# Second aided tile per round in layer 2: the SP queue fetches one source-row tile that the Pool gather used to fetch

A Trainium2 kernel in raw Bass, reviewed for correctness before it was run.

## The reference

~~~python
import numpy as np
import jax
import jax.numpy as jnp
def _softmax(x, axis=-1):
    return jax.nn.softmax(x, axis=axis)
def _gelu(x):
    return jax.nn.gelu(x, approximate=True)
def _silu(x):
    return jax.nn.silu(x)
def _sigmoid(x):
    return jax.nn.sigmoid(x)
def _layernorm(x, axis=-1, eps=1e-05):
    m = jnp.mean(x, axis=axis, keepdims=True)
    v = jnp.var(x, axis=axis, keepdims=True)
    return (x - m) / jnp.sqrt(v + eps)
def _scatter_add(tgt, idx, src, axis=0):
    return tgt.at[idx].add(src)
def _segment_sum(src, seg, n):
    return jax.ops.segment_sum(src, seg, n)
kernel_name = 'mk_gnn_resnorm_d1_gnn_r8_2c6a2f'
def setup_inputs(seed: int=0):
    np.random.seed(seed)
    _w = jnp.asarray
    def _rec_inputs():
        import jax
        import jax.numpy as jnp
        _gk = jax.random.key(seed)
        x = -0.000202 + 1 * jax.random.normal(jax.random.fold_in(_gk, 1), (6250, 128), jnp.float32)
        _s = jax.random.randint(jax.random.fold_in(_gk, 2), (50000,), 0, 6250, jnp.int32)
        _d = jax.random.randint(jax.random.fold_in(_gk, 3), (50000,), 0, 6250, jnp.int32)
        _loop = jnp.arange(6250, dtype=jnp.int32)
        src = jnp.concatenate([_s, _d, _loop])
        dst = jnp.concatenate([_d, _s, _loop])
        _o = jnp.argsort(dst, stable=True)
        src = src[_o]
        dst = dst[_o]
        edge_attr_128 = -8.16379e-05 + 0.999858 * jax.random.normal(jax.random.fold_in(_gk, 12), (106250, 128), jnp.float32)
        return (x, src, dst, edge_attr_128)
    x, src, dst, edge_attr_128 = _rec_inputs()
    def _L0_gnn_setup():
        import jax, jax.numpy as jnp
        import numpy as np
        N = 6250
        E = 100000
        D = 128
        def _egat_conv(x, e, src, dst, W_ni, W_nj, W_fij, W_node, attn):
            f = (x @ W_ni.T)[src] + (x @ W_nj.T)[dst] + e @ W_fij.T
            f = jax.nn.leaky_relu(f, negative_slope=0.2)
            score = f @ attn
            m = jax.ops.segment_max(score, dst, num_segments=N)
            a = jnp.exp(score - m[dst])
            denom = jax.ops.segment_sum(a, dst, num_segments=N)
            a = a / denom[dst]
            h = x @ W_node.T
            h_out = jax.ops.segment_sum(h[src] * a[:, None], dst, num_segments=N)
            return (h_out, f)
        if __name__ == '__main__':
            out = reference(**setup_inputs())
            print(out.shape, out.dtype)
        key = jax.random.key(seed)
        ks = jax.random.split(key, 14)
        stdv = 1.0 / np.sqrt(D)
        u = lambda k, shape: jax.random.uniform(k, shape, jnp.float32, -stdv, stdv)
        inp = {'node_feats': jax.random.normal(ks[0], (N, D), jnp.float32), 'edge_feats': jax.random.normal(ks[1], (E, D), jnp.float32), 'src': jax.random.randint(ks[2], (E,), 0, N), 'dst': jax.random.randint(ks[3], (E,), 0, N), 'W1_ni': u(ks[4], (D, D)), 'W1_nj': u(ks[5], (D, D)), 'W1_fij': u(ks[6], (D, D)), 'W1_node': u(ks[7], (D, D)), 'attn1': u(ks[8], (D,)), 'W2_ni': u(ks[9], (D, D)), 'W2_nj': u(ks[10], (D, D)), 'W2_fij': u(ks[11], (D, D)), 'W2_node': u(ks[12], (D, D)), 'attn2': u(ks[13], (D,))}
        return inp
    _L0_gnn_all = _L0_gnn_setup()
    _L0_gnn_in = {k: v for k, v in _L0_gnn_all.items() if k in ('W1_ni', 'W1_nj', 'W1_fij', 'W1_node', 'attn1', 'W2_ni', 'W2_nj', 'W2_fij', 'W2_node', 'attn2')}
    del _L0_gnn_all
    return {'x': x, 'src': src, 'dst': dst, 'edge_attr_128': edge_attr_128, 'L0_gnn_W1_ni': _L0_gnn_in['W1_ni'], 'L0_gnn_W1_nj': _L0_gnn_in['W1_nj'], 'L0_gnn_W1_fij': _L0_gnn_in['W1_fij'], 'L0_gnn_W1_node': _L0_gnn_in['W1_node'], 'L0_gnn_attn1': _L0_gnn_in['attn1'], 'L0_gnn_W2_ni': _L0_gnn_in['W2_ni'], 'L0_gnn_W2_nj': _L0_gnn_in['W2_nj'], 'L0_gnn_W2_fij': _L0_gnn_in['W2_fij'], 'L0_gnn_W2_node': _L0_gnn_in['W2_node'], 'L0_gnn_attn2': _L0_gnn_in['attn2']}
def reference(x, src, dst, edge_attr_128, L0_gnn_W1_ni, L0_gnn_W1_nj, L0_gnn_W1_fij, L0_gnn_W1_node, L0_gnn_attn1, L0_gnn_W2_ni, L0_gnn_W2_nj, L0_gnn_W2_fij, L0_gnn_W2_node, L0_gnn_attn2):
    import jax
    import jax.numpy as jnp
    def _L0_gnn_ref(node_feats, edge_feats, src, dst, W1_ni, W1_nj, W1_fij, W1_node, attn1, W2_ni, W2_nj, W2_fij, W2_node, attn2):
        import jax, jax.numpy as jnp
        import numpy as np
        N = 6250
        E = 100000
        D = 128
        def _egat_conv(x, e, src, dst, W_ni, W_nj, W_fij, W_node, attn):
            f = (x @ W_ni.T)[src] + (x @ W_nj.T)[dst] + e @ W_fij.T
            f = jax.nn.leaky_relu(f, negative_slope=0.2)
            score = f @ attn
            m = jax.ops.segment_max(score, dst, num_segments=N)
            a = jnp.exp(score - m[dst])
            denom = jax.ops.segment_sum(a, dst, num_segments=N)
            a = a / denom[dst]
            h = x @ W_node.T
            h_out = jax.ops.segment_sum(h[src] * a[:, None], dst, num_segments=N)
            return (h_out, f)
        if __name__ == '__main__':
            out = reference(**setup_inputs())
            print(out.shape, out.dtype)
        h0, h1 = _egat_conv(node_feats, edge_feats, src, dst, W1_ni, W1_nj, W1_fij, W1_node, attn1)
        h0 = jax.nn.relu(h0) + node_feats
        h1 = jax.nn.relu(h1) + edge_feats
        h0b, _ = _egat_conv(h0, h1, src, dst, W2_ni, W2_nj, W2_fij, W2_node, attn2)
        return h0b + node_feats
    x = _layernorm(x + _L0_gnn_ref(x, edge_attr_128, src, dst, L0_gnn_W1_ni, L0_gnn_W1_nj, L0_gnn_W1_fij, L0_gnn_W1_node, L0_gnn_attn1, L0_gnn_W2_ni, L0_gnn_W2_nj, L0_gnn_W2_fij, L0_gnn_W2_node, L0_gnn_attn2), axis=-1)
    return x
_drawn_inputs = setup_inputs
def setup_inputs(seed=0):
    import zlib
    import numpy as np
    out = dict(_drawn_inputs(seed))
    spreads = {}
    factors = {'edge_attr_128': 3.312,
     'L0_gnn_W1_ni': 7.857,
     'L0_gnn_W1_nj': 8.0,
     'L0_gnn_W1_fij': 8.0,
     'L0_gnn_W1_node': 6.513,
     'L0_gnn_attn1': 8.0,
     'L0_gnn_W2_ni': 3.373,
     'L0_gnn_W2_nj': 7.436,
     'L0_gnn_W2_fij': 3.044}
    for name, (base, spread) in spreads.items():
        noise = np.random.default_rng([zlib.crc32(name.encode()), seed]).standard_normal(out[name].shape)
        drawn = base * np.exp(spread * noise) if base else spread * noise
        out[name] = jnp.asarray(drawn.astype(out[name].dtype))
    for name, factor in factors.items():
        out[name] = (out[name] * factor).astype(out[name].dtype)
    return out
~~~

## The kernel before

This version passed the check below.

Parts that the change does not touch are left out, as marked.

~~~python
import concourse.bass as bass
from concourse import mybir
from contextlib import ExitStack
N, E, D = 6250, 106250, 128
P = 128
TG = 4
GC = 8
GS = 4
WIN = 42
TC = TG * GC
W = TG * P
CH = -(-E // (TC * P))
NT = CH * TC
NG = CH * GC
NS = -(-(N + P) // W)
NP = NS * W
XB = 3
BIG = 1e38
SLOPE = 0.2
EPS = 1e-5
LAG = GC + 5
NB = 121
LEAD = 56
TAIL = 256
FILL = {0: 1, 1: 2, 2: 5, 3: 3, 4: 2, 5: 1}
CHAIN_FILL = {1: {2: 3, 3: 1}, 2: {2: 3, 3: 2, 4: 1}}
SORTED = "dst lies in [0, N], its padding at N"
EARLY = CH - 2
READY = EARLY * 2 * NB - LEAD
SPEC = 20
AT_END = 8
FAR = 14
LATER = (EARLY + 1) * 2 * NB - LEAD
SINGLE = [(u,) for u in range(FAR)]
PAIRS = [(u, u + 1) for u in range(FAR, SPEC, 2)]
NEAR = SINGLE + PAIRS
NEAR_AT = {j - 1: (j,) for j in range(2, len(NEAR))}
NEAR_AT[0] = (0, 1)
TILES = -(-E // P)
SHORT = NT - TILES
AIDED = (CH - XB) // XB
AID_AT = 2 * XB - 1
IN_RANGE = "src lies in [0, N)"
ROWS_AT = [5, 7, 5, 6, 7, 6, 6, 7]
def first_row(turn, g):
    before = 0 if turn == 0 else ROWS_AT[GC - 1] + (turn - 1) * sum(ROWS_AT)
    at = before + (0 if turn == 0 else sum(ROWS_AT[0:g]))
    return at, max(0, min(ROWS_AT[g], P - at))
class Layer:
    def __init__(self, sem, gathered, n, edges_in, proj, table, h1_out):
        self.n = n
        self.edges_in, self.proj = edges_in, proj
        self.table, self.h1_out = table, h1_out
        self.loaded = [sem(f"loaded{n}_{g}") for g in range(GS)]
        self.gathered = gathered
        self.uses_before = [(n - 1) * ((CH + XB - 1 - b) // XB) for b in range(XB)]
        self.dst_in = sem(f"dst_in{n}")
        self.xt_made = sem(f"xt_made{n}") if h1_out is not None else None
        self.xt_copied = sem(f"xt_copied{n}") if h1_out is not None else None
        self.gap_made = sem(f"gap_made{n}") if h1_out is not None else None
        self.onehot_made = sem(f"onehot_made{n}")
        self.z_made = sem(f"z_made{n}")
# ... lines 63 to 72 left out
        self.a_made = sem(f"a_made{n}")
        self.num_made = sem(f"num_made{n}")
        self.num_added = sem(f"num_added{n}")
        self.dve_step = sem(f"dve_step{n}")
        self.slab_in = sem(f"slab_in{n}")
        self.sum_made = sem(f"sum_made{n}")
        self.h_made = sem(f"h_made{n}")
        self.proj_made = sem(f"proj_made{n}") if h1_out is not None else None
        self.rows_made = sem(f"rows_made{n}")
        self.rows_copied = sem(f"rows_copied{n}") if h1_out is not None else None
        self.high = sem(f"high{n}") if h1_out is not None else None
        self.rest = sem(f"rest{n}") if h1_out is not None else None
        self.middle = sem(f"middle{n}") if h1_out is not None else None
        self.low = sem(f"low{n}") if h1_out is not None else None
        self.var_made = sem(f"var_made{n}") if h1_out is None else None
        self.std_made = sem(f"std_made{n}") if h1_out is None else None
        self.norm_made = sem(f"norm_made{n}") if h1_out is None else None
        self.out_made = sem(f"out_made{n}") if h1_out is None else None
        self.ni_copied = sem(f"ni_copied{n}") if h1_out is not None else None
        self.slab_stored = sem(f"slab_stored{n}")
        self.line_in = sem(f"line_in{n}") if h1_out is None else None
        self.rows_in = sem(f"rows_in{n}") if h1_out is None else None
        self.aided_in = sem(f"aided_in{n}") if h1_out is None else None
        self.proj_stored = sem(f"proj_stored{n}") if h1_out is not None else None
class Parts:
    def __init__(self, sem, name):
        self.high = sem(f"{name}_high")
        self.rest = sem(f"{name}_rest")
        self.middle = sem(f"{name}_middle")
        self.low = sem(f"{name}_low")
        self.stored = [sem(f"{name}_stored{q}") for q in range(4)]
class Steps:
    def __init__(self, eng, sem):
        self.eng, self.sem, self.base, self.k = eng, sem, 0, 0
    def __call__(self, ins):
        self.k += 1
        ins.then_inc(self.sem, 1)
        self.eng.wait_ge(self.sem, self.base + self.k)
def lead(layer, n):
    if layer == 1:
        return max(4, 14 - (n - XB * GC) // 6) if n >= XB * GC else None
    return (4 if n >= 5 * GC else GC) if n >= GC else None
def slab_at(k):
    if isinstance(k, int) and k == 0:
        return 0, (2 * NB - LEAD) // 2
    if isinstance(k, int) and k == CH - 1:
        return N - TAIL, TAIL // 2
    return k * (2 * NB) - LEAD, NB
def groups_of(table, s, otherwise):
    return [m for m in table.get(s - NG, otherwise) if 0 <= m < NG]
def masked(s):
    twos = {-4: [NG - 16], -3: [NG - 15, NG - 14], -2: [NG - 13, NG - 12], -1: [NG - 11, NG - 10],
            0: [NG - 9], 1: [], 2: [], 3: [], 4: [NG - 8, NG - 7]}
    return groups_of(twos, s, [s - LAG + 1 if s < NG else s - LAG + 2])
def summed(s):
    ends = {-3: [NG - 16], -2: [NG - 15, NG - 14], -1: [NG - 13], 0: [NG - 12, NG - 11], 1: [NG - 10], 2: [NG - 9],
            3: [], 4: []}
    return groups_of(ends, s, [s - LAG])
def added(s):
    return summed(s - 1)
def slab_slots(n, c):
    return {CH - 1: (5, 5), CH: (3, 4) if n == 1 else (4, 6)}.get(c, (6, 7))
def above(eng, sem, value):
    if not isinstance(value, int) or value > 0:
        eng.wait_ge(sem, value)
def program(nc, eT, xT, xrows, idxC, idxR, idxE, dstT, dstC, dst8, ends, w_fij1, w_ni1, w_nj1, w_node1, attn1,
            w_fij2, w_ni2, w_nj2, w_node2, attn2, out):
    f32, bf16, i32 = mybir.dt.float32, mybir.dt.bfloat16, mybir.dt.int32
    ALU, ACT = mybir.AluOpType, mybir.ActivationFunctionType
    DVE_, SP_, ACT_ = mybir.EngineType.DVE, mybir.EngineType.SP, mybir.EngineType.Activation
    proj = [nc.dram_tensor(f"proj{n}", [NP, 3 * D], bf16, kind="Internal").ap() for n in (1, 2)]
    x_table = nc.dram_tensor("x_table", [NP, 2 * D], f32, kind="Internal").ap()
    h0_table = nc.dram_tensor("h0_table", [NP, 2 * D], f32, kind="Internal").ap()
    h1T = nc.dram_tensor("h1T", [NG, P, W], f32, kind="Internal").ap()
    relrow = nc.dram_tensor("relrow", [NG, W], bf16, kind="Internal").ap()
    relrow_g = nc.dram_tensor("relrow_g", [NG, W], bf16, kind="Internal").ap()
    ctx = ExitStack()
    with ctx:
        def sb(name, shape, dt=f32):
            return ctx.enter_context(nc.sbuf_tensor(name, shape, dt))
        def pb(name):
            return ctx.enter_context(nc.psum_tensor(name, [P, W], f32))
        def sem(name):
            return ctx.enter_context(nc.semaphore(name))
# ... lines 157 to 167 left out
        FIJ, NI, NJ, NODE = 0, 1, 2, 3
        dst_rows = sb("dst_rows", [TC, P], i32)
        rel_col = sb("rel_col", [P, NT], bf16)
        fits = sb("fits", [1, 4], i32)
        span = sb("span", [1, NG])
        widest = sb("widest", [1, 1])
        base_row = sb("base_row", [1, NT], i32)
        group_row = sb("group_row", [1, NG], i32)
        part_row = sb("part_row", [1, NG], i32)
        cont = sb("cont", [1, NT + 1], bf16)
        keepA = sb("keepA", [1, NT + 1], bf16)
        keepE = sb("keepE", [1, NT + 1], bf16)
        penC = sb("penC", [1, NT + 1], bf16)
        penA = sb("penA", [1, NT + 1], bf16)
        penE = sb("penE", [1, NT + 1], bf16)
        edge_in = [sb(f"edge_in{g}", [P, W]) for g in range(GS)]
        window = [sb(f"window{g}", [P, 3 * TG, P], bf16) for g in range(GS // 2)]
        stage = sb("stage", [P, 2 * P])
        line = sb("line", [1, P], i32)
        rel_bc = [sb(f"rel_bc{g}", [P, W], bf16) for g in range(GS)]
        xsrc = [sb(f"xsrc{b}", [P, TC, 2 * P]) for b in range(XB)]
        node_of = sb("node_of", [P, 4], i32)
        missing = sb("missing", [P, SPEC], i32)
        idx_slot = [sb(f"idx_slot{b}", [P, TC], i32) for b in range(XB)]
        onehot = [sb(f"onehot{s}", [P, W], bf16) for s in range(2)]
        zc = [sb(f"zc{s}", [P, W]) for s in range(2)]
        h1 = [sb(f"h1_{s}", [P, W]) for s in range(GS)]
        fT = [sb(f"fT{s}", [P, W]) for s in range(2)]
        amat = [sb(f"amat{s}", [P, TG, P]) for s in range(4)]
        numT = sb("numT", [P, NP])
        score_sb = sb("score_sb", [TC, P])
        keep = sb("keep", [TC, P + 1])
        pen = sb("pen", [TC, P + 1])
        isF = sb("isF", [TC, P])
        isL = sb("isL", [TC, P])
# ... lines 203 to 253 left out
        pair = [ctx.enter_context(nc.psum_tensor(f"pair{s}", [P, 2 * W], f32)) for s in range(2)]
# ... lines 255 to 258 left out
        END_F, END_B = bSM[0:1, 128:128 + TC], bSM[0:1, 160:160 + TC]
        CD = bSM[0:TC, 192:194]
        SEND_F, SEND_B = bSM[0:1, 224:224 + TC], bSM[0:1, 256:256 + TC]
        SCD = bSM[0:TC, 288:290]
        ACOL, TCOL, CCOL = bSM[:, 320:320 + TC], bSM[:, 352:352 + TC], bSM[:, 384:385]
# ... lines 264 to 315 left out
        def back(m, q, t, by):
            return m - by, (q - by) % 2, (q - by) % 4, t if q >= by else t - 1
        def act_parts(act, made, parts, table, m, q, t, lag):
            if reached(m, lag) and not (isinstance(m, int) and m >= NS + lag):
                k, s, u, w = back(m, q, t, lag)
# ... lines 321 to 345 left out
        def _(sp):
            sp.dma_start(idx_slot[0][:, :], idxC[0, :, :]).then_inc(idx_in[0], 16)
            sp.dma_start(dst8_t[:, :, :], dst8).then_inc(rel8_in, 16)
            sp.dma_start(base_all[:, :], ends[0:1, :].partition_broadcast(P)).then_inc(graph_in, 16)
            sp.dma_start(dst_col[:, :], dstT).then_inc(graph_in, 16)
            sp.dma_start(base_row[:, :], ends[0:1, :]).then_inc(graph_in, 16)
            sp.dma_start(last_row[:, :], ends[1:2, :]).then_inc(graph_in, 16)
            sp.dma_start(idx_slot[1][:, :], idxC[1, :, :]).then_inc(idx_in[1], 16)
            sp.dma_start(idx_slot[2][:, :], idxC[2, :, :]).then_inc(idx_in[2], 16)
            def slab_in(arrived, used):
                def body(m, s, q, t):
                    above(sp, used, m - 3)
                    sp.dma_start(slab[q], xT[:, bass.ds(m * W, W)]).then_inc(arrived[q], 16)
                return body
            def ni_out(m, q):
# ... lines 361 to 375 left out
            def slab_load(L, k):
                at, nb = slab_at(k)
                if L.n == 2 and isinstance(k, int) and k == 0:
                    sp.wait_ge(L1.h_made, CH)
                above(sp, L.h_made, k)
                sp.sem_inc(sp_passed, 1)
                sp.dma_start(xslab[:, 0:2 * nb], xT[:, bass.ds(at, 2 * nb)]).then_inc(L.slab_in, 16)
            def load_edges(L, n, q, narrow):
                sp.dma_start(edge_in[q][:, :], L.edges_in[bass.ds(n, 1), :, :].rearrange(
                    "o p w -> (o p) w")).then_inc(L.loaded[q], 16)
                sp.dma_start(rel_bc[q][:, :], (relrow_g if narrow else relrow)[bass.ds(n, 1), :].partition_broadcast(P)
                             ).then_inc(L.loaded[q], 16)
            def load_layer(L, narrow):
                def first_nodes(row, at, count, most):
                    _, first = nc.values_load_multi_w_load_instructions(
                        row[0:1, bass.ds(at, count)], engines=(SP_,), min_val=0, max_val=most,
                        skip_runtime_bounds_check_because=SORTED)
                    return first
                def chunk(c, idx_to):
                    if narrow:
                        first = first_nodes(part_row, c * GC, GC, 3 * N)
                    for g in range(GC):
                        n, q = c * GC + g, g % GS
                        if narrow and g == 5 and not (isinstance(c, int) and c < 2):
                            slab_load(L, c - 2)
                        above(sp, L.z_made, n - (GS - 1))
                        if g == GS - 1 and idx_to is not None:
                            sp.dma_start(idx_slot[idx_to][:, :], idxC[bass.ds(c + 2, 1), :, :].rearrange(
                                "o p t -> (o p) t")).then_inc(idx_in[idx_to], 16)
                        if g == GC - 2:
                            if isinstance(c, int) and c == 0:
                                if L.n == 2:
                                    sp.wait_ge(L1.soft_dve, CH * 6)
                            else:
                                sp.wait_ge(L.soft_dve, (c - 1) * 6 + 1)
                            sp.dma_start(dst_rows[:, :], dstC[bass.ds(c, 1), :, :].rearrange("o t p -> (o t) p")
                                         ).then_inc(L.dst_in, 16)
                        if L.h1_out is not None:
                            above(sp, L.h1_made, n - (GS - 1))
                        if not (L.n == 2 and isinstance(c, int) and n < GS):
                            load_edges(L, n, q, narrow)
                        if narrow:
                            sp.dma_start(window[q % 2][:, q // 2, :], L.proj.rearrange("n (h d) -> (n h) d", h=3)[
                                bass.ds(first[g], P), :]).then_inc(L.loaded[q], 16)
                        else:
                            first = first_nodes(base_row, n * TG, TG, N)
                            above(sp, L.z_made, n - 1)
                            sp.sem_inc(sp_passed, 1)
                            for i in range(TG):
                                sp.dma_start(window[q % 2][:, 3 * i:3 * i + 3, :].rearrange("p h d -> p (h d)"),
                                             L.proj[bass.ds(first[i], P), :]).then_inc(L.loaded[q], 16)
                        if L.h1_out is not None and not (isinstance(c, int) and n < GS):
                            store_h1(L, n - GS, q)
                return chunk
            def store_h1(L, n, q):
                sp.wait_ge(L.h1_made, n + 1)
                sp.dma_start(L.h1_out[bass.ds(n, 1), :, :].rearrange("o p w -> (o p) w"), h1[q][:, :]
                             ).then_inc(L.h1_stored[q], 16)
            def layer(L, narrow):
                chunk = load_layer(L, narrow)
                for c in range(XB):
                    chunk(c, (c + 2) % XB if c > 0 else None)
                turns = 0 if narrow else (CH - 2 - XB) // XB
                if not narrow:
                    with sp.Fori(0, turns) as j:
                        for b in range(XB):
                            chunk(j * XB + (XB + b), (b + 2) % XB)
                for c in range(XB + turns * XB, CH):
                    chunk(c, (c + 2) % XB if c + 2 < CH else None)
                if L.n == 1:
                    sp.wait_ge(L.z_made, EARLY * GC)
                    sp.dma_start(idx_slot[XB - 1][:, :], idxC[XB - 1, :, :]).then_inc(idx_in[XB - 1], 16)
                if narrow:
                    slab_load(L, CH - 2)
                if L.n == 1:
                    sp.wait_ge(L.z_made, NG)
                    for c in range(XB - 1):
                        sp.dma_start(idx_slot[c][:, :], idxC[c, :, :]).then_inc(idx_in[c], 16)
                    for n in range(NG - GS, NG):
                        store_h1(L, n, n % GS)
                    for q in range(GS):
                        sp.wait_ge(L.h1_stored[q], 16 * (NG // GS))
                    sp.wait_ge(L.num_made, EARLY * GC)
                    for part, at in zip(near_idx, (0, 2 * AT_END * P)):
                        count = min(2 * AT_END * P, SPEC * P - at)
                        sp.dma_start(part[:, 0:count], idxE[0:1, at:at + count].partition_broadcast(P)
                                     ).then_inc(near_idx_in, 16)
                    if narrow:
                        sp.wait_ge(L.slab_stored, 16 * EARLY)
                    for n in range(GS):
                        load_edges(L2, n, n, narrow)
# ... lines 467 to 486 left out
            sp.wait_ge(pad_copied, 16)
            sp.wait_ge(L1.proj_stored, 16 * CH)
            either(L2)
            sp.wait_ge(L2.slab_stored, 16 * CH)
        @block.gpsimd
        def _(pool):
# ... lines 493 to 501 left out
            def layer(L):
                def follow(n, i):
# ... lines 504 to 511 left out
                    if i == 2:
                        if m - LAG + 1 <= 0:
                            return
                        pool.wait_ge(L.num_made, m - LAG + 1)
                    if i == 3:
                        pool.wait_ge(L.edges_summed, m + 2)
                    pool.sem_inc(pool_passed, 1)
                def chunk(c, b, again, rounds):
                    x_only = L.n == 1 and isinstance(c, int) and c < 2
                    table, width = (xrows, P) if x_only else (L.table, 2 * P)
                    pool.wait_ge(idx_in[b], (rounds + (L.uses_before[b] + 1)) * 16)
                    pool.sem_inc(pool_passed, 1)
                    for g in range(GC):
                        if L.n == 2 and isinstance(c, int) and c == XB - 1:
                            if g < SPEC // TG:
                                continue
                            if g * TG == TC - AT_END:
                                pool.wait_ge(near_made, 2 * AT_END)
                        if again:
                            pool.wait_ge(L.num_made, (c - XB) * GC + g + 1)
                            pool.sem_inc(pool_passed, 1)
                        ends = isinstance(c, int) and c == CH - 1 and g == GC - 1
                        aided = L.n == 2 and XB <= c < XB + AIDED * XB and b == AID_AT % XB and g == GC - 1
                        for i in range(g * TG, g * TG + TG - (SHORT if ends else aided)):
                            follow(c * GC + g, i - g * TG)
                            pool.indirect_dma_start(
                                xsrc[b][:, i, 0:width], None, table,
                                bass.IndirectOffsetOnAxis(ap=idx_slot[b][:, i:i + 1], axis=0)
                            ).then_inc(L.gathered[b][g], 16)
                for c in range(XB):
                    if L.n == 1 and c == 2:
                        pool.wait_ge(x_copied, 32)
                        for q in range(4):
                            pool.wait_ge(p_ni_stored[q], 16 * slot_uses[q])
                    if L.n == 1 and c == 2:
                        pool.wait_ge(p_made, NS)
                        for q in range(4):
                            pool.wait_ge(p_parts.stored[q], 16 * slot_uses[q])
                    chunk(c, c, False, 0)
                for c in range(XB, CH):
                    chunk(c, c % XB, True, c // XB)
            def gather_early():
                b = XB - 1
                pool.wait_ge(idx_in[b], (L2.uses_before[b] + 1) * 16)
                pool.wait_ge(L1.num_made, EARLY * GC)
                pool.wait_ge(L1.slab_stored, 16 * EARLY)
                for i in range(SPEC):
                    ready = READY if i < FAR else LATER
                    if i == FAR:
                        pool.wait_ge(L1.slab_stored, 16 * (EARLY + 1))
                    pool.indirect_dma_start(
                        xsrc[b][:, i, :], None, h0_table[0:ready, :],
# ... lines 564 to 566 left out
            gather_early()
            pool.wait_ge(L1.slab_stored, 16 * CH)
            layer(L2)
        @block.scalar
        def _(act):
            for k, w in enumerate(consts):
                act.dma_start(wts[:, k, :], w).then_inc(const_in, 16)
            act.dma_start(attn[:, 0:1], attn1).then_inc(const_in, 16)
            act.dma_start(attn[:, 1:2], attn2).then_inc(const_in, 16)
            even = N // P * P
            act.dma_start(x_table[0:even, 0:D], xrows[0:even, :]).then_inc(x_copied, 16)
            act.dma_start(x_table[even:N, 0:D], xrows[even:N, :]).then_inc(x_copied, 16)
            def project(m, s, q, t):
                act_parts(act, p_made, p_parts, proj[0], m, q, t, 0)
# ... lines 581 to 588 left out
            def slab_copies(L, k):
# ... lines 590 to 598 left out
                act.wait_ge(L.proj_made, k + 1)
                nc.scalar.copy(rows[0:nb, :, P:2 * P], products[:, :, 0, :]).then_inc(L.ni_copied, 1)
                if isinstance(k, int) and k >= EARLY - 1:
                    slab_rows(L, k)
# ... lines 603 to 620 left out
            def slab_rows(L, k):
                at, nb = slab_at(k)
                act.wait_ge(L.ni_copied, k + 1)
                act.dma_start(h0_table[bass.ds(at, 2 * nb), :].rearrange("(b p) d -> p b d", p=nb),
                              slab_tile(k)[0:nb, :, :]).then_inc(L.slab_stored, 16)
            def slab_store(L, k):
                at, nb = slab_at(k)
                rows = lambda t: t[bass.ds(at, 2 * nb), :].rearrange("(b p) d -> p b d", p=nb)
                if L.n == 2:
                    act.wait_ge(L.out_made, k + 1)
                    act.dma_start(rows(out), nrows[0:nb, :, 0:P]).then_inc(L.slab_stored, 16)
                    return
                if not (isinstance(k, int) and k >= EARLY - 1):
# ... lines 634 to 637 left out
            def layer(L, narrow):
                def slot(c, g, front, soft, aid):
# ... lines 640 to 667 left out
                    if L.n == 2 and aid is not None:
                        aided_rows(*aid, c, g)
                def aided_rows(turn, u, begins, c, g):
                    if turn == 2 and g == GC - 3 and begins:
                        act.dma_start(line[:, :], idxR[bass.ds(u + 1, 1), :]).then_inc(L.line_in, 16)
                    if turn == 2 and g == GC - 2 and reached(u, 0):
                        act.wait_ge(L.rows_in, u * (16 * P) + 16 * P)
                        act.wait_ge(L.num_made, c * GC - GC)
                        act.dma_start(xsrc[AID_AT % XB][:, TC - 1, :], stage[:, :]).then_inc(L.aided_in, 16)
                    if turn == 2 and g == GC - 1 and begins:
                        above(act, L.aided_in, u * 16 + 16)
# ... lines 679 to 687 left out
                    for p, row in enumerate(rows):
                        act.dma_start(stage[at + p:at + p + 1, :], L.table[bass.ds(row, 1), :]).then_inc(L.rows_in, 16)
                def gap(c, g):
                    n, s, q = c * GC + g, g % 2, g % GS
# ... lines 692 to 720 left out
                if L.n == 2:
                    act.wait_ge(L1.slab_stored, 16 * CH)
                turn(1, True, True, (2, -1, True))
                turn(2, True, True, (0, 0, False))
# ... lines 725 to 760 left out
        def _(pe):
# ... lines 762 to 773 left out
            def layer(L, narrow):
                ready = 48 if narrow else 96
                fij, ni = wts[:, (L.n - 1) * 4 + FIJ, :], wts[:, (L.n - 1) * 4 + NI, :]
                def transposed_rows(n):
                    b, g = n // GC, n % GC
                    pe.wait_ge(L.gathered[b][g], 16 * TG)
                    above(pe, L.xt_copied, n)
                    for i in range(TG):
                        last = tp(bXT[:, i * P:i * P + P], xsrc[b][:, g * TG + i, 0:P], ident[:, :])
                    last.then_inc(L.xt_made, 1)
                def z_sum(c, g, b, rounds):
                    x_only = L.n == 1 and isinstance(c, int) and c < 2
                    n, s, q = c * GC + g, g % 2, g % GS
                    above(pe, L.f_made if L.h1_out is None else L.h1_made, n - 1)
                    pe.wait_ge(L.loaded[q], (c * (GC // GS) + g // GS + 1) * ready)
                    mm(bZ[s][:, :], fij, edge_in[q][:, :], start=True, stop=False).then_inc(L.edges_summed, 1)
                    if x_only:
                        pe.wait_ge(L.xt_copied, n + 1)
                        mm(bZ[s][:, :], ni, xsT[s][:, :], start=False, stop=False)
                    else:
                        uses = rounds + (L.uses_before[b] + 1)
                        short = 0
                        if b == (CH - 1) % XB and g == GC - 1:
                            short = SHORT * (L.n - 1 + (isinstance(c, int) and c == CH - 1))
                        if L.n == 2 and b == XB - 1 and g < SPEC // TG:
                            uses = rounds + L.uses_before[b]
                        if L.n == 2 and isinstance(c, int) and c == XB - 1 and g < SPEC // TG:
                            pe.wait_ge(fixed, (g + 1) * TG)
                        elif L.n == 2 and b == AID_AT % XB and g == GC - 1:
                            above(pe, L.aided_in, rounds * 16)
                            pe.sem_inc(pe_passed, 1)
                            earlier = (L.uses_before[b] + 1) * (16 * TG)
                            pe.wait_ge(L.gathered[b][g], rounds * (16 * (TG - 1)) + earlier)
                        else:
                            pe.wait_ge(L.gathered[b][g], uses * (16 * TG) - 16 * short)
                        for i in range(TG):
                            mm(bZ[s][:, i * P:i * P + P], xsrc[b][:, g * TG + i, P:2 * P], ident[:, :],
                                      start=False, stop=False, is_transpose=True, skip_group_check=True)
                    pe.wait_ge(L.onehot_made, n + 1)
                    if narrow:
                        last = mm(bZ[s][:, :], window[q % 2][:, q // 2, :], onehot[s][:, :], start=False, stop=True)
                    else:
                        for i in range(TG):
                            for part in range(3):
                                mm(bZ[s][:, i * P:i * P + P], window[q % 2][:, 3 * i + part, :],
                                   onehot[s][:, i * P:i * P + P], start=False, stop=False, skip_group_check=True)
                        last = mm(bZ[s][:, :], zero_row[:, :], onehot[s][0:1, :], start=False, stop=True)
                    last.then_inc(L.z_made, 1)
# ... lines 822 to 831 left out
                def partial(n, g, b, width=WIN):
# ... lines 833 to 835 left out
                    for i in range(TG):
# ... lines 837 to 840 left out
                        else:
                            last = mm(bAG[s][:, i * P:i * P + P], rows, a[:, i, :], start=True, stop=True)
                    last.then_inc(L.num_made, 1)
                def ends_to_row(k, step, f, b):
                    pe.wait_ge(L.soft_dve, k * 6 + step)
# ... lines 846 to 859 left out
                def slab_sum(k, added):
# ... lines 861 to 864 left out
                    else:
                        above(pe, L.h_made, k)
                        if isinstance(k, int) and k == 0:
                            pe.wait_ge(L1.rows_copied, CH)
                    mm(bXT[:, 0:2 * nb], wts[:, (L.n - 1) * 4 + NODE, :], numT[:, bass.ds(at, 2 * nb)],
                       start=True, stop=True).then_inc(L.sum_made, 1)
                def slab_rest(k):
# ... lines 872 to 874 left out
                    if L.n == 2:
                        if isinstance(k, int) and k == 0:
                            pe.wait_ge(L1.low, CH)
                        above(pe, L.out_made, k)
                        for b in range(2):
# ... lines 880 to 890 left out
                def near_products(j):
                    pe.wait_ge(near_made, NEAR[j][-1] + 1)
                    if j == 0:
                        pe.wait_ge(L1.ni_copied, CH)
                        pe.wait_ge(L1.rows_copied, CH)
                        pe.wait_ge(L1.low, CH)
                    if j == 1:
                        pe.wait_ge(L1.h_made, CH)
                    if j >= 2:
                        pe.wait_ge(fixed, NEAR[j - 2][-1] + 1)
                    for u in NEAR[j]:
# ... lines 902 to 907 left out
                        last.then_inc(fix_made, 1)
                def keep_busy(count):
                    for _ in range(count):
                        mm(bZ[0][:, 0:2 * P], ident[:, :], wts[:, 0:2, :], start=True, stop=True)
                def turn(c, b, rounds, front, soft):
                    fill = (CHAIN_FILL[L.n] if narrow else FILL) if isinstance(c, int) and c == CH else {}
                    for g in range(GC):
# ... lines 915 to 958 left out
                        if g in fill:
                            if g == min(fill):
                                pe.wait_ge(L.f_made if L.h1_out is None else L.h1_made, NG)
                            keep_busy(fill[g])
                if L.n == 1:
# ... lines 964 to 994 left out
        def _(dve):
# ... lines 996 to 1055 left out
            def layer(L, narrow):
# ... lines 1057 to 1076 left out
                def row_maxima(k):
# ... lines 1078 to 1080 left out
                    v.tensor_tensor(seg[:, :], scanF[:, :], scanB[:, :], ALU.max).then_inc(L.soft_dve, 1)
                def chain(k, at, ends_f, ends_b, from_before, row, back, pa, pe_, pc, op0, op1, last):
                    dve.wait_ge(L.soft_pe, k * 5 + at - 1)
                    v.tensor_tensor(u1[0:1, :], ends_f, pc[0:1, bass.ds(k * TC + 1, TC)], op0)
# ... lines 1085 to 1144 left out
                def add_sums(n, s, node=None):
                    nodes = [node] if narrow else first_nodes(base_row, n * TG, TG)
                    dve.wait_ge(L.num_made, n + 1)
                    for i, node in enumerate(nodes):
                        w = WIN if narrow else P
# ... lines 1150 to 1153 left out
                        else:
                            ins.then_inc(L.num_added, 1)
                            dve.wait_ge(L.num_added, n + 1)
                def first_nodes(row, at, count):
                    _, vals = nc.values_load_multi_w_load_instructions(
                        row[0:1, bass.ds(at, count)], engines=(DVE_,), min_val=0, max_val=N,
# ... lines 1160 to 1208 left out
                def find_missing():
# ... lines 1210 to 1217 left out
                    for q in range(1, GS):
                        dve.wait_ge(L1.h1_stored[q], 16 * (NG // GS))
                def make_near(j):
                    if j >= 2:
# ... lines 1222 to 1355 left out
STEPS = {1: 42, 2: 42}
def kernel(**inputs):
    import numpy as np
    import concourse.bacc as bacc
    from concourse import mybir as _mybir
    from concourse.bass_utils import run_bass_kernel_spmd as run
    x = np.asarray(inputs["x"])
    src = np.asarray(inputs["src"])
    dst = np.asarray(inputs["dst"])
    edges = np.asarray(inputs["edge_attr_128"])
    ep = NT * P
    srcp = np.concatenate([src, np.zeros(ep - E, src.dtype)])
    dstp = np.concatenate([dst, np.full(ep - E, N, dst.dtype)])
    edgep = np.concatenate([edges, np.zeros((ep - E, D), edges.dtype)])
    xp = np.concatenate([x, np.zeros((NP - N, D), x.dtype)])
    t = np.ascontiguousarray
    arrays = {
        "eT": t(edgep.reshape(NG, W, D).transpose(0, 2, 1)),
        "xT": t(xp.T),
        "xrows": t(x),
        "idxC": t(srcp.reshape(CH, TC, P).transpose(0, 2, 1)),
        "idxR": t(srcp.reshape(CH, TC, P)[AID_AT:AID_AT + XB * AIDED:XB, TC - 1, :]),
        "idxE": t(srcp.reshape(CH, TC, P)[XB - 1, 0:SPEC].reshape(1, SPEC * P)),
        "dstT": t(dstp.reshape(NT, P).T),
        "dstC": t(dstp.reshape(CH, TC, P)),
        "dst8": t(dstp.reshape(NT // 8, 8, P)),
        "ends": t(dstp.reshape(NT, P)[:, [0, P - 1]].T),
    }
    for layer in ("1", "2"):
        for w in ("fij", "ni", "nj", "node"):
            arrays[f"w_{w}{layer}"] = t(np.asarray(inputs[f"L0_gnn_W{layer}_{w}"]).T)
        arrays[f"attn{layer}"] = t(np.asarray(inputs[f"L0_gnn_attn{layer}"]).reshape(D, 1))
    nc = bacc.Bacc("TRN2", target_bir_lowering=False, num_devices=1)
    args = {n: nc.dram_tensor(n, a.shape, _mybir.dt.from_np(a.dtype), kind="ExternalInput").ap()
            for n, a in arrays.items()}
    out = nc.dram_tensor("out", (N, D), _mybir.dt.from_np(x.dtype), kind="ExternalOutput").ap()
    program(nc, out=out, **args)
    r = run(nc, [arrays], core_ids=[0])
    return r.results[0]["out"]
~~~

## The change

In layer 2 the Pool engine's indirect gathers pace the pipeline, and the Activation queue already fetches the last tile of every third chunk row by row. This change gives the tile before it to the SP queue. SP reads the source indices from a new array `idxS`, spreads 128 single-row DMAs over 23 group slots into `sp_stage`, and copies the finished tile into the gather buffer. Pool then skips two gathers in each aided group, and TensorE waits on the new completion semaphore and a smaller gather count.

~~~diff
--- before.py
+++ after.py
@@ -41,8 +41,13 @@
 AIDED = (CH - XB) // XB
 AID_AT = 2 * XB - 1
 IN_RANGE = "src lies in [0, N)"
 ROWS_AT = [5, 7, 5, 6, 7, 6, 6, 7]
+AIDES = 2
+SP_SLOTS = 2 * GC + 7
+def sp_rows(k):
+    more, each = P % SP_SLOTS, P // SP_SLOTS
+    return k * each + min(k, more), each + (1 if k < more else 0)
 def first_row(turn, g):
     before = 0 if turn == 0 else ROWS_AT[GC - 1] + (turn - 1) * sum(ROWS_AT)
     at = before + (0 if turn == 0 else sum(ROWS_AT[0:g]))
     return at, max(0, min(ROWS_AT[g], P - at))
@@ -92,8 +97,11 @@
         self.slab_stored = sem(f"slab_stored{n}")
         self.line_in = sem(f"line_in{n}") if h1_out is None else None
         self.rows_in = sem(f"rows_in{n}") if h1_out is None else None
         self.aided_in = sem(f"aided_in{n}") if h1_out is None else None
+        self.sp_line_in = sem(f"sp_line_in{n}") if h1_out is None else None
+        self.sp_rows_in = sem(f"sp_rows_in{n}") if h1_out is None else None
+        self.sp_aided_in = sem(f"sp_aided_in{n}") if h1_out is None else None
         self.proj_stored = sem(f"proj_stored{n}") if h1_out is not None else None
 class Parts:
     def __init__(self, sem, name):
         self.high = sem(f"{name}_high")
@@ -134,9 +142,9 @@
     return {CH - 1: (5, 5), CH: (3, 4) if n == 1 else (4, 6)}.get(c, (6, 7))
 def above(eng, sem, value):
     if not isinstance(value, int) or value > 0:
         eng.wait_ge(sem, value)
-def program(nc, eT, xT, xrows, idxC, idxR, idxE, dstT, dstC, dst8, ends, w_fij1, w_ni1, w_nj1, w_node1, attn1,
+def program(nc, eT, xT, xrows, idxC, idxR, idxS, idxE, dstT, dstC, dst8, ends, w_fij1, w_ni1, w_nj1, w_node1, attn1,
             w_fij2, w_ni2, w_nj2, w_node2, attn2, out):
     f32, bf16, i32 = mybir.dt.float32, mybir.dt.bfloat16, mybir.dt.int32
     ALU, ACT = mybir.AluOpType, mybir.ActivationFunctionType
     DVE_, SP_, ACT_ = mybir.EngineType.DVE, mybir.EngineType.SP, mybir.EngineType.Activation
@@ -183,8 +191,10 @@
         edge_in = [sb(f"edge_in{g}", [P, W]) for g in range(GS)]
         window = [sb(f"window{g}", [P, 3 * TG, P], bf16) for g in range(GS // 2)]
         stage = sb("stage", [P, 2 * P])
         line = sb("line", [1, P], i32)
+        sp_stage = sb("sp_stage", [P, 2 * P])
+        sp_line = sb("sp_line", [1, P], i32)
         rel_bc = [sb(f"rel_bc{g}", [P, W], bf16) for g in range(GS)]
         xsrc = [sb(f"xsrc{b}", [P, TC, 2 * P]) for b in range(XB)]
         node_of = sb("node_of", [P, 4], i32)
         missing = sb("missing", [P, SPEC], i32)
@@ -390,9 +400,9 @@
                     _, first = nc.values_load_multi_w_load_instructions(
                         row[0:1, bass.ds(at, count)], engines=(SP_,), min_val=0, max_val=most,
                         skip_runtime_bounds_check_because=SORTED)
                     return first
-                def chunk(c, idx_to):
+                def chunk(c, idx_to, at=None):
                     if narrow:
                         first = first_nodes(part_row, c * GC, GC, 3 * N)
                     for g in range(GC):
                         n, q = c * GC + g, g % GS
@@ -425,22 +435,57 @@
                                 sp.dma_start(window[q % 2][:, 3 * i:3 * i + 3, :].rearrange("p h d -> p (h d)"),
                                              L.proj[bass.ds(first[i], P), :]).then_inc(L.loaded[q], 16)
                         if L.h1_out is not None and not (isinstance(c, int) and n < GS):
                             store_h1(L, n - GS, q)
+                        if L.n == 2:
+                            aided_rows(L, c if at is None else at, g)
                 return chunk
+            def aided_rows(L, c, g):
+                if isinstance(c, int):
+                    begun, b = c // XB, c % XB
+                else:
+                    begun, b = c
+                    c = XB + b
+                if c < XB and (c, g) == (XB - 1, 0):
+                    sp.wait_ge(L1.slab_stored, 16 * CH)
+                    sp.dma_start(sp_line[:, :], idxS[0:1, :]).then_inc(L.sp_line_in, 16)
+                if b == XB - 1 and g > 2:
+                    u, k = begun, g - 3
+                elif b == XB - 1:
+                    u, k = begun - 1, 2 * GC + 5 + g
+                else:
+                    u, k = begun - 1, 5 + b * GC + g
+                if isinstance(u, int) and not 0 <= u < AIDED:
+                    return
+                if b == XB - 1 and g == 2:
+                    sp.wait_ge(L.sp_rows_in, u * (16 * P) + 16 * P)
+                    sp.wait_ge(L.num_made, u * (XB * GC) + XB * GC)
+                    sp.dma_start(xsrc[AID_AT % XB][:, TC - 2, :], sp_stage[:, :]).then_inc(L.sp_aided_in, 16)
+                    sp.dma_start(sp_line[:, :], idxS[bass.ds(u + 1, 1), :]).then_inc(L.sp_line_in, 16)
+                    return
+                if k == 0:
+                    above(sp, L.sp_aided_in, u * 16)
+                    sp.wait_ge(L.sp_line_in, u * 16 + 16)
+                    sp.sem_inc(sp_passed, 1)
+                at, count = sp_rows(k)
+                _, rows = nc.values_load_multi_w_load_instructions(
+                    sp_line[0:1, at:at + count], engines=(SP_,), min_val=0, max_val=N - 1,
+                    skip_runtime_bounds_check_because=IN_RANGE)
+                for p, row in enumerate(rows):
+                    sp.dma_start(sp_stage[at + p:at + p + 1, :], L.table[bass.ds(row, 1), :]).then_inc(L.sp_rows_in, 16)
             def store_h1(L, n, q):
                 sp.wait_ge(L.h1_made, n + 1)
                 sp.dma_start(L.h1_out[bass.ds(n, 1), :, :].rearrange("o p w -> (o p) w"), h1[q][:, :]
                              ).then_inc(L.h1_stored[q], 16)
             def layer(L, narrow):
                 chunk = load_layer(L, narrow)
                 for c in range(XB):
                     chunk(c, (c + 2) % XB if c > 0 else None)
-                turns = 0 if narrow else (CH - 2 - XB) // XB
+                turns = 0 if narrow else (CH - 2 - XB) // XB - 1
                 if not narrow:
                     with sp.Fori(0, turns) as j:
                         for b in range(XB):
-                            chunk(j * XB + (XB + b), (b + 2) % XB)
+                            chunk(j * XB + (XB + b), (b + 2) % XB, (j + 1, b))
                 for c in range(XB + turns * XB, CH):
                     chunk(c, (c + 2) % XB if c + 2 < CH else None)
                 if L.n == 1:
                     sp.wait_ge(L.z_made, EARLY * GC)
@@ -530,9 +575,9 @@
                         if again:
                             pool.wait_ge(L.num_made, (c - XB) * GC + g + 1)
                             pool.sem_inc(pool_passed, 1)
                         ends = isinstance(c, int) and c == CH - 1 and g == GC - 1
-                        aided = L.n == 2 and XB <= c < XB + AIDED * XB and b == AID_AT % XB and g == GC - 1
+                        aided = AIDES * (L.n == 2 and XB <= c < XB + AIDED * XB and b == AID_AT % XB and g == GC - 1)
                         for i in range(g * TG, g * TG + TG - (SHORT if ends else aided)):
                             follow(c * GC + g, i - g * TG)
                             pool.indirect_dma_start(
                                 xsrc[b][:, i, 0:width], None, table,
@@ -800,11 +845,12 @@
                         if L.n == 2 and isinstance(c, int) and c == XB - 1 and g < SPEC // TG:
                             pe.wait_ge(fixed, (g + 1) * TG)
                         elif L.n == 2 and b == AID_AT % XB and g == GC - 1:
                             above(pe, L.aided_in, rounds * 16)
+                            above(pe, L.sp_aided_in, rounds * 16)
                             pe.sem_inc(pe_passed, 1)
                             earlier = (L.uses_before[b] + 1) * (16 * TG)
-                            pe.wait_ge(L.gathered[b][g], rounds * (16 * (TG - 1)) + earlier)
+                            pe.wait_ge(L.gathered[b][g], rounds * (16 * (TG - AIDES)) + earlier)
                         else:
                             pe.wait_ge(L.gathered[b][g], uses * (16 * TG) - 16 * short)
                         for i in range(TG):
                             mm(bZ[s][:, i * P:i * P + P], xsrc[b][:, g * TG + i, P:2 * P], ident[:, :],
@@ -1374,8 +1420,10 @@
         "xT": t(xp.T),
         "xrows": t(x),
         "idxC": t(srcp.reshape(CH, TC, P).transpose(0, 2, 1)),
         "idxR": t(srcp.reshape(CH, TC, P)[AID_AT:AID_AT + XB * AIDED:XB, TC - 1, :]),
+        "idxS": t(np.concatenate([srcp.reshape(CH, TC, P)[AID_AT:AID_AT + XB * AIDED:XB, TC - 2, :],
+                                  np.zeros((1, P), srcp.dtype)])),
         "idxE": t(srcp.reshape(CH, TC, P)[XB - 1, 0:SPEC].reshape(1, SPEC * P)),
         "dstT": t(dstp.reshape(NT, P).T),
         "dstC": t(dstp.reshape(CH, TC, P)),
         "dst8": t(dstp.reshape(NT // 8, 8, P)),
~~~

## The check

The check is the build for the chip, then a run in the instruction-level simulator with its race detector on. The run must end, and the outputs must be finite and agree with the reference within bounds. The ways it can end:

A. it passes
B. a data race: two accesses to the same memory (SBUF, PSUM or DRAM) that nothing orders, a PSUM bank conflict among them
C. a semaphore race: a wait that different increments can meet, or an increment or clear that is not ordered with a wait and can change what the wait sees
D. deadlock or hang: instructions wait on each other for ever, whether the build finds the cycle, the simulator stops, or the run times out
E. NaN or inf turns up in an output or on the way
F. wrong values: finite, but they differ from the reference by more than the check allows
G. a read of memory that was never written or still holds another tile's data, or an access out of bounds
H. the build refuses the kernel: no space, an operand or instruction that the hardware rules do not allow, or a check of the builder such as low-precision accumulation
I. the chip stops the program with an error

## The review, before the run

Constants: CH=26, GC=8, TC=32, XB=3, AIDED=7, AID_AT=5. The aided chunks are 5, 8, …, 23, all in buffer 2, group 7.

**Slots.** `SP_SLOTS` is 23. `sp_rows` gives 13 slots of 6 rows and 10 slots of 5, so 128 in all. For u=0, chunk 2 groups 3–7 give k=0..4, chunk 3 gives 5..12, chunk 4 gives 13..20, and chunk 5 groups 0–1 give 21 and 22. Chunk 5 group 2 is the store. Every row is fetched once, before the store.

**Trips.** Unrolled, u=-1 and u=7 return early, so u runs 0..6. In the wide loop there are now 6 turns (chunks 3..20). `(j + 1, b)` equals `(c // XB, c % XB)`, and u stays within 0..6. Chunks 21..25 are unrolled, so the range check applies there. The last `idxS[bass.ds(u + 1, 1), :]` uses row 7, which is the padding row of an 8-row array.

**Gather counts.** Pool issues tiles 28 and 29 in an aided group; SP fills 30 (`TC - 2`) and Activation fills 31. `gathered[2][7]` stands at 9·64 after layer-2 chunk 2 and gains 32 per round. PE waits for `rounds * (16 * (TG - AIDES)) + earlier`, which is 576+32r and matches exactly. Groups below 5 and the `ends` case do not change.

**xsrc reuse.** The store into `xsrc[2][:, 30, :]` waits for `num_made >= 24u+24`, the end of chunk 3u+2, which is the previous user. Pool's own wait for that group gives the same number. PE reads after `sp_aided_in >= rounds * 16`, which totals 112 at chunk 23, equal to seven stores.

**sp_stage.** The store waits for all `16 * P` increments of its round. At k=0 the next round waits for `sp_aided_in >= 16u` before any row is overwritten.

**sp_line.** The reload is issued after the last register load, in SP program order, and after that round's row DMAs have landed. The next read waits for `sp_line_in >= 16u+16`. Each increment of 16 is observed before the next load is issued, so no wait can be met by the wrong load.

**h0_table.** SP waits for `L1.slab_stored >= 16 * CH` at chunk 2, before its first row read. Pool already waits for that value before the gathers of `layer(L2)`, so SP's wait cannot close a cycle.

**Deadlock.** At the store SP is at group 24u+42 and needs `num_made` 24u+24. PE sums group 24u+23 at about step 24u+36. SP has already issued the loads for that step, and `z_made >= 24u+39` has been met. PE needs the aided tile at group 24u+47, five groups after the store slot.

**Skipped `follow` call.** Pool now also loses the i=2 wait in an aided group. That wait looks like pacing only. Buffer reuse is held by `pool.wait_ge(L.num_made, (c - XB) * GC + g + 1)`. `idx_slot` reuse is held by `z_made`, since PE waits for every gather that was actually issued.

**Layout and numerics.** `idxS` holds `srcp` per partition for tile 30, the same ordering as `idxC`. The copied rows are the same fp32 rows, so the numbers do not change.

**Least trusted.**
- The two new tensors take 1.5 KiB per partition. The other visible tensors sum to about 192.6 KB of roughly 213 KB usable by the Trainium skill's SBUF page, and part of the allocation is hidden.
- The final load of `sp_line` (padding row) is never waited for. Nothing reads or rewrites `sp_line` after it, and it is issued well before SP's final wait.
- In the narrow branch SP holds 8 window starts and up to 6 row indices in registers together. Activation already loads 7 rows at once.

Chances: A 74%, B 5%, C 5%, D 4%, E 1%, F 2%, G 1%, H 7%, I 1%.

Forecast: A

## The result

The version failed with a semaphore race.

~~~text
SemaphoreRace: The program ends on core 0 but no engine of the core is ordered after these semaphore increments. Wait for each on core 0 before the program ends (a plain Pool drain also waits for Pool's own DMAs):
  semaphore $223 sp_line_in2: SP (I-20253) (incremented it to 128)
~~~

## The repair

A later version passed the same check. Against the failing version:

~~~diff
--- before.py
+++ after.py
@@ -453,20 +453,22 @@
                 elif b == XB - 1:
                     u, k = begun - 1, 2 * GC + 5 + g
                 else:
                     u, k = begun - 1, 5 + b * GC + g
                 if isinstance(u, int) and not 0 <= u < AIDED:
                     return
                 if b == XB - 1 and g == 2:
                     sp.wait_ge(L.sp_rows_in, u * (16 * P) + 16 * P)
                     sp.wait_ge(L.num_made, u * (XB * GC) + XB * GC)
+                    sp.sem_inc(sp_passed, 1)
                     sp.dma_start(xsrc[AID_AT % XB][:, TC - 2, :], sp_stage[:, :]).then_inc(L.sp_aided_in, 16)
-                    sp.dma_start(sp_line[:, :], idxS[bass.ds(u + 1, 1), :]).then_inc(L.sp_line_in, 16)
+                    if not (isinstance(u, int) and u == AIDED - 1):
+                        sp.dma_start(sp_line[:, :], idxS[bass.ds(u + 1, 1), :]).then_inc(L.sp_line_in, 16)
                     return
                 if k == 0:
                     above(sp, L.sp_aided_in, u * 16)
                     sp.wait_ge(L.sp_line_in, u * 16 + 16)
                     sp.sem_inc(sp_passed, 1)
                 at, count = sp_rows(k)
                 _, rows = nc.values_load_multi_w_load_instructions(
                     sp_line[0:1, at:at + count], engines=(SP_,), min_val=0, max_val=N - 1,
                     skip_runtime_bounds_check_because=IN_RANGE)
@@ -1415,20 +1417,19 @@
     edgep = np.concatenate([edges, np.zeros((ep - E, D), edges.dtype)])
     xp = np.concatenate([x, np.zeros((NP - N, D), x.dtype)])
     t = np.ascontiguousarray
     arrays = {
         "eT": t(edgep.reshape(NG, W, D).transpose(0, 2, 1)),
         "xT": t(xp.T),
         "xrows": t(x),
         "idxC": t(srcp.reshape(CH, TC, P).transpose(0, 2, 1)),
         "idxR": t(srcp.reshape(CH, TC, P)[AID_AT:AID_AT + XB * AIDED:XB, TC - 1, :]),
-        "idxS": t(np.concatenate([srcp.reshape(CH, TC, P)[AID_AT:AID_AT + XB * AIDED:XB, TC - 2, :],
-                                  np.zeros((1, P), srcp.dtype)])),
+        "idxS": t(srcp.reshape(CH, TC, P)[AID_AT:AID_AT + XB * AIDED:XB, TC - 2, :]),
         "idxE": t(srcp.reshape(CH, TC, P)[XB - 1, 0:SPEC].reshape(1, SPEC * P)),
         "dstT": t(dstp.reshape(NT, P).T),
         "dstC": t(dstp.reshape(CH, TC, P)),
         "dst8": t(dstp.reshape(NT // 8, 8, P)),
         "ends": t(dstp.reshape(NT, P)[:, [0, P - 1]].T),
     }
     for layer in ("1", "2"):
         for w in ("fij", "ni", "nj", "node"):
             arrays[f"w_{w}{layer}"] = t(np.asarray(inputs[f"L0_gnn_W{layer}_{w}"]).T)
~~~

## Which parts matter

Each of these was run through the same check:

- only the part of the repair at lines 462 to 463 (from `sp.dma_start(xsrc[AID_AT % XB][:, TC - 2, :], sp_stage[:, :]).then_inc`) of the failing version: passed the check
- only the part of the repair at lines 1424 to 1425 (from `"idxS": t(np.concatenate([srcp.reshape(CH, TC, P)[AID_AT:AID_AT + XB *`) of the failing version: was refused by the build ("IndexError: For AP AP { tensor: Py(0x7fa840517560), offset: Int(0), ap: BoxedI64Pairs([[128, 7], [1, 128]]), const_val: None, runtime_checks: RuntimeChecks(None), dep_tracking_offset: None }, index DynSlice(start=7, size=1, step=1), with start_max=7, for dimension 0 is out of range [0, 7). This range may be overly conservative - you can refine it with nc.s_assert_within/ge/le() /   line 524, in either: layer(L, True) /   line 489, in layer: chunk(c, (c + 2) % XB if c + 2 < CH else None)")

## Why

The fault is the unconditional prefetch at the end of the store slot in `aided_rows`: `sp.dma_start(sp_line[:, :], idxS[bass.ds(u + 1, 1), :]).then_inc(L.sp_line_in, 16)`. It fetches the index line for round u+1 even when there is no such round.

With CH=26 and XB=3, AIDED is (26-3)//3 = 7, so u runs from 0 to 6. Semaphore `sp_line_in2` is incremented by eight loads:

- Chunk 2, group 0 loads row 0 and brings it to 16.
- The store slot of round u, at group 2 of chunk 3u+5, loads row u+1 and brings it to 16(u+2). For u=6, in chunk 23, that is 128.

The only wait is at `k == 0`: `sp.wait_ge(L.sp_line_in, u * 16 + 16)`. Its largest value is 112, for u=6 in chunk 20, group 3. In chunk 23, group 3, u would be 7, and `if isinstance(u, int) and not 0 <= u < AIDED:` returns before any wait. No wait covers the eighth load's increment, so the program ends unordered after it. The tool says the same: SP "incremented it to 128".

SP's last wait, `sp.wait_ge(L2.slab_stored, 16 * CH)`, is on another semaphore, raised by stores that Activation issues. It does not cover this load's increment.

The curing line is `if not (isinstance(u, int) and u == AIDED - 1):`. With it the increments stop at 112, which the `k == 0` wait of the last round observes. In the store slot inside the `Fori` of the wide branch u is a loop value from 0 to 5, so the reload there is always wanted. This is a cure and not a silencing, because the useless DMA is gone.

The runs agree. The part at lines 462 to 463 passed alone, with the padded `idxS` still in place. Dropping the padding row alone was refused, because `DynSlice(start=7` lies outside `[0, 7)`. That refusal shows the last load does ask for row 7. The shorter `idxS` is tidying that becomes possible once the guard is in.

The added `sp.sem_inc(sp_passed, 1)` stands beside the guard, apparently within the same tested part, and no run separates them. It touches another semaphore, so it cannot remove the reported increment. Whether the check would also object without it is not settled (not run). Keeping the load and adding a wait for 128 before SP ends should also answer this message (not run).

## On a chip

Little harm is likely on a chip: the last load brings a row of zeros into `sp_line`, which nothing reads afterwards, and it is issued in chunk 23 with two chunks still to come. What remains is that no wait counts its increment, and the Trainium skill's page on DMA bandwidth and descriptors wants a DMA semaphore at 0 at first use. Nothing shown says when the semaphore is cleared or measures such a case.

## The review in hindsight

The review found the very load and then dismissed it: "The final load of `sp_line` (padding row) is never waited for. Nothing reads or rewrites `sp_line` after it, and it is issued well before SP's final wait." That judges it as a data hazard and by elapsed time. It assumes, without checking, that an earlier issue and a later wait on a different semaphore order the increment. `sp.wait_ge(L2.slab_stored, 16 * CH)` does not count this DMA, so its increment stays unordered at the program's end.

The `sp_line` paragraph is right in what it concludes about the waits, but "Each increment of 16 is observed before the next load is issued" covers the first seven loads only: the eighth has no successor, so the sentence says nothing about it.

Comparing totals would have shown it: eight increments make 128, and the largest wait is 112. The padding row in `idxS` was a signpost, because it exists only to give that eighth load a legal address, while `idxR` for the Activation queue has none. The cause was therefore named, but C was given 5%.

The slot, gather-count and buffer-reuse arithmetic met no contradiction in the runs.

## What to carry to other kernels

For every semaphore that a DMA raises, compare the total of all increments with the largest value any engine waits for; an excess that nothing else orders before the end (the tool message names a plain Pool drain, for Pool's own DMAs) is a fault to this check even if nobody reads the data. A loop that prefetches for the next trip needs a guard on its last trip, or something that orders the last load before the program ends, such as a wait after it or, for Pool's own DMAs, a plain Pool drain. A padding row added so that a prefetch stays in bounds is a sign that such an extra load exists. A later wait on a different semaphore does not by itself order it: the Trainium skill's DMA page names the DMA's own full completion count as the ordering to rely on.
